# A change to a kernel

A Trainium2 kernel in Tile for eight cores. Each change is traced through the code before it is run; then its result is given, and at the end why.

## The inputs

From the reference program:

~~~python
kernel_name = 'mk_recurrent_d1_jaxref_r4_78e0d2'
~~~

The reference program's inputs, by name, type and shape, before any split over the cores:

~~~text
L0_attn_x: bfloat16 [8, 512, 512]
L0_attn_Wq: bfloat16 [512, 512]
L0_attn_Wk: bfloat16 [512, 512]
L0_attn_Wv: bfloat16 [512, 512]
L0_attn_Wo: bfloat16 [512, 512]
L0_attn_Wg1: bfloat16 [512, 32]
L0_attn_Wg2: bfloat16 [32, 512]
L0_attn_norm_weight: bfloat16 [512]
L0_ffn_gate_w: bfloat16 [16, 512]
L0_ffn_Wg: bfloat16 [16, 512, 128]
L0_ffn_Wu: bfloat16 [16, 512, 128]
L0_ffn_Wd: bfloat16 [16, 128, 512]
L0_ffn_sWg: bfloat16 [512, 128]
L0_ffn_sWu: bfloat16 [512, 128]
L0_ffn_sWd: bfloat16 [128, 512]
L0_ffn_shared_gate_w: bfloat16 [512, 1]
~~~

## The kernel

This version passes the check below. Parts that the changes do not touch are left out, as marked.

~~~python
from contextlib import ExitStack
import numpy as np
import ml_dtypes
import concourse.bass as bass
import concourse.tile as tile
from concourse import mybir
from concourse.libnrt import PhysicalAddress, logical_to_physical_core_id
from concourse.replica_groups import get_dma_mask_from_physical
BF = mybir.dt.bfloat16
F32 = mybir.dt.float32
ACT = mybir.ActivationFunctionType
ALU = mybir.AluOpType
D = 512
T = 512
H = 16
HD = 32
C = 128
# ... lines 18 to 23 stand in the diff
    bf = ml_dtypes.bfloat16
    slope = 2.0 ** (-8.0 * (np.arange(H) + 1.0) / H)
    half = HD // 2
    theta = 10000.0 ** (-2.0 * np.arange(half) / HD)
    ang = np.arange(T)[:, None] * theta[None, :]
    cos, sin = np.cos(ang), np.sin(ang)
    cos32 = np.concatenate([cos, cos], 1)
    sin32 = np.concatenate([-sin, sin], 1)
    p = np.arange(128)
    i = np.arange(C, dtype=np.float64)
    tab = {}
    tab["ident"] = np.eye(128)
    tab["ones"] = np.ones((128, 128))
# ... lines 37 to 42 stand in the diff
    tab["decq"] = np.stack([decq[4 * j + p // 32] for j in range(4)], 1).reshape(128, 4 * C)
    tab["deck"] = np.exp(-slope[None] * (C - 1.0 - i[:, None]))
    tab["mask"] = (p[:, None] // 32 == p[None] // 32).astype(np.float64)
    lam = np.exp(-slope * C)
    tab["lam"] = np.stack([lam[4 * j + p // 32] for j in range(4)], 1)
    diff = i[None, :] - i[:, None]
# ... lines 49 to 55 stand in the diff
            at += tab[k].shape[1]
        packs.append((np.concatenate([tab[k] for k in names], 1).astype(np.float32).astype(bf), off))
    return packs
def _rsqrt(nc, eng, pool, out, v, shape, steps):
# ... lines 60 to 73 stand in the diff
    x = ins["L0_attn_x"]
    packs = _tables()
    with ExitStack() as ctx:
        wp = ctx.enter_context(tc.tile_pool(name="wp", bufs=1))
        act = ctx.enter_context(tc.tile_pool(name="act", bufs=1))
        tmp = ctx.enter_context(tc.tile_pool(name="tmp", bufs=2))
        psA = ctx.enter_context(tc.tile_pool(name="psA", bufs=4, space=bass.MemoryType.PSUM))
        psM = ctx.enter_context(tc.tile_pool(name="psM", bufs=2, space=bass.MemoryType.PSUM))
        psC = ctx.enter_context(tc.tile_pool(name="psC", bufs=2, space=bass.MemoryType.PSUM))
        def bankA(shape, dt=F32):
            return psA.tile(shape, dt, name="A")
        def bankM(shape, dt=F32):
            return psM.tile(shape, dt, name="M")
        def bankC(shape, dt=F32):
            return psC.tile(shape, dt, name="C")
        xs = act.tile([128, NT, D], BF, name="xs")
        xv = x[0].rearrange("(c p) d -> p c d", p=128)
        const = {}
        def load_pack(i, eng):
            arr, off = packs[i]
            t = wp.tile(list(arr.shape), BF, name=f"pack{i}")
            eng.dma_start(out=t[:], in_=nc.inline_tensor(arr, name=f"ctab{i}")[:, :])
            for k, (a, n) in off.items():
                const[k] = t[:, a : a + n]
        def load_w(name, n):
# ... lines 99 to 110 stand in the diff
        nc.scalar.dma_start(out=gw16[:], in_=ins["L0_ffn_gate_w"][:, :])
        nc.sync.dma_start(out=xs[:, 2, :], in_=xv[:, 2, :])
# ... lines 113 to 147 stand in the diff
        rstd = act.tile([128, NT], F32, name="rstd")
        nmean = act.tile([128, NT], F32, name="nmean")
        xn = [tmp.tile([128, D], BF, name="xn", bufs=4) for _ in range(NT)]
        xT = act.tile([128, 4, T], BF, name="xT")
        xnT = act.tile([128, 4, T], BF, name="xnT")
        st = {}
        def stats(t):
            st[t] = tmp.tile([128, 6], F32, name="st", bufs=4)
            nc.vector.bn_stats(st[t][:], xs[:, t, :])
        def spread(ts):
            us = slice(ts[0], ts[-1] + 1)
            for t in ts:
                nc.vector.bn_aggr(mv[:, t, :], st[t][:])
            nc.scalar.activation(sd[:, us], mv[:, us, 1], ACT.Sqrt, bias=eps[:])
        def norm(ts):
            us = slice(ts[0], ts[-1] + 1)
            nc.vector.reciprocal(rstd[:, us], sd[:, us])
            for t in ts:
# ... lines 166 to 171 stand in the diff
            for c in range(4):
                nc.tensor.transpose(px[:, c, :], sv[:, c, :], ident)
            nc.scalar.copy(dst, px[:])
        kr = act.tile([128, NT, D], BF, name="kr")
        qr = {}
        qkT = act.tile([128, 2, 4, T], BF, name="qkT")
        qd = act.tile([128, 4, T], BF, name="qd")
        vs = act.tile([128, NT, D], BF, name="vs")
        vd = act.tile([128, 3, D], BF, name="vd")
        g1 = act.tile([HD, T], BF, name="g1")
        th = act.tile([128, NT, D], BF, name="th")
        qk = {}
        def proj(t, w):
            pp = bankA([128, D])
            for c in range(4):
                nc.tensor.matmul(pp[:], xnT[:, c, tsl[t]], w[:, c, :], start=c == 0, stop=c == 3)
            return pp
        def gate(t):
            pg = bankM([128, D])
            nc.tensor.matmul(pg[:], g1[:, tsl[t]], wg2[:], start=True, stop=True)
            nc.scalar.activation(th[:, t, :], pg[:], ACT.Tanh, scale=0.5)
        def proj_qk(t, a):
            if a == 0:
                qk[t] = tmp.tile([128, 2, D], BF, name="qks")
            nc.scalar.activation(qk[t][:, a, :], proj(t, (wq, wk)[a])[:], ACT.Silu)
        def rot(t):
            s = qk[t]
            t1 = s[:].rearrange("p q (h d) -> p (q h) d", d=HD)
            t2 = tmp.tile([128, 2 * H, 2, 16], BF, name="t2")
            sv = s[:].rearrange("p q (h a d) -> p (q h) a d", a=2, d=16)
            cosb = const["cos"][:, t * HD : (t + 1) * HD].unsqueeze(1).to_broadcast([128, 2 * H, HD])
            sk = const["sin"][:, t * HD : (t + 1) * HD].rearrange("p (a d) -> p a d", a=2)
            for a in range(2):
                nc.vector.tensor_mul(
                    t2[:, :, a, :], sv[:, :, 1 - a, :], sk[:, a, :].unsqueeze(1).to_broadcast([128, 2 * H, 16])
                )
            nc.vector.tensor_mul(t1, t1, cosb)
            qr[t] = tmp.tile([128, D], BF, name="qr")
            for a, dst in ((0, qr[t][:]), (1, kr[:, t, :])):
                hh = slice(a * H, a * H + H)
                nc.vector.tensor_add(
                    dst,
                    t1[:, hh].rearrange("p h d -> p (h d)"),
                    t2[:, hh].rearrange("p h a d -> p (h a d)"),
                )
        def qk_T(t):
            pT = bankC([128, 2, 4, 128], BF)
            for a in range(2):
                for j in range(4):
# ... lines 221 to 233 stand in the diff
                )
        gwT = act.tile([128, 4, E + 1], BF, name="gwT")
        csum = act.tile([128, E + 1], F32, name="csum")
# ... lines 237 to 249 stand in the diff
            transpose_x(xn[t][:], xnT[:, :, tsl[t]], bankC)
        def logits():
            pl = bankC([128, NT, 32])
            for t in range(NT):
                for c in range(4):
                    nc.tensor.matmul(pl[:, t, : E + 1], xT[:, c, tsl[t]], gwT[:, c, :], start=c == 0, stop=c == 3)
            for t in range(NT):
# ... lines 257 to 263 stand in the diff
                nc.vector.max_index(i8[:, t, :], m8[:, t, :], L[:, t, :E])
        ctx.enter_context(
            tc.manual_schedule(
                engines={mybir.EngineType.PE, mybir.EngineType.Activation, mybir.EngineType.DVE}
            )
        )
        nc.scalar.activation(sd[:, 0:1], eps[:], ACT.Sqrt)
        raw_T(0)
        stats(0)
        spread([0])
        stats(1)
        norm([0])
        raw_T(1)
        norm_T(0)
        pt = bankC([128, 4, E], BF)
        gv = gw16[:].rearrange("e (p c) -> e c p", c=4)
        for c in range(4):
            nc.tensor.transpose(pt[:, c, :], gv[:, c, :], ident[:E, :E])
        stats(2)
        stats(3)
        spread([1, 2, 3])
# ... lines 285 to 403 stand in the diff
                nc.scalar.activation(sg[:], pm[:, 0, :], ACT.Silu)
                hsh[t] = tmp.tile([128, F], BF, name="hsh")
                nc.vector.scalar_tensor_tensor(hsh[t][:], pm[:, 1, :], cw[:, t, 4:5], sg[:], ALU.mult, ALU.mult)
            return go
        def flip(t):
            pT = bankC([128, 4, 128], BF)
            for b in range(4):
                nc.tensor.transpose(pT[:, b, :], hs[t][:, b].rearrange("p k g -> p (k g)"), ident)
            hT[t] = tmp.tile([128, 4, 128], BF, name="hT")
            nc.scalar.copy(hT[t][:], pT[:])
        def flip_shared(t):
            pT = bankC([128, 128], BF)
            nc.tensor.transpose(pT[:], hsh[t][:], ident)
            hshT[t] = tmp.tile([128, 128], BF, name="hshT")
            nc.scalar.copy(hshT[t][:], pT[:])
        def down(t):
            def go():
                parts = 2 if t == NT - 1 else 1
                n = D // parts
                for i in range(parts):
                    cols = slice(i * n, (i + 1) * n)
                    acc = bankC([128, n])
                    for b in range(4):
                        nc.tensor.matmul_sparse(
                            acc[:], hT[t][:, b, :], tagd[:, t, :], ed[:, :, b, cols], start=b == 0, stop=False
                        )
                    nc.tensor.matmul(acc[:], hshT[t][:], swd[:, cols], start=False, stop=True)
                    gs[t, i] = tmp.tile([128, n], BF, name="gs")
                    nc.scalar.activation(gs[t, i][:], acc[:], ACT.Silu)
# ... lines 433 to 457 stand in the diff
                    units.pop(0)()
        S = act.tile([128, 3, 4, 128], BF, name="S")
        dT = const["dT"].rearrange("p (h j t) -> p h j t", h=4, j=4)
        maskb = const["mask"].unsqueeze(1).to_broadcast([128, 4, 128])
        lamb = const["lam"].unsqueeze(2).to_broadcast([128, 4, 128])
        def state(c):
            pS = bankC([128, 4, 128])
            for j in range(4):
                js = slice(j * 128, (j + 1) * 128)
                nc.tensor.matmul(pS[:, j, :], kr[:, c, js], vd[:, c, js], start=True, stop=True)
            if c == 0:
                nc.vector.tensor_mul(S[:, 0], pS[:], maskb)
            else:
# ... lines 471 to 480 stand in the diff
                    hp = slice(32 * h, 32 * h + 32)
                    nc.tensor.matmul(
                        psc[h][:, j, :], qkT[hp, 1, j, tsl[c]], qkT[hp, 0, j, tsl[c]], start=True, stop=True
                    )
            sc[c] = tmp.tile([128, 4, 4, C], BF, name="sc")
# ... lines 486 to 494 stand in the diff
                if c > 0:
                    nc.tensor.matmul(
                        po[:, j * 128 : (j + 1) * 128],
                        qd[:, j, tsl[c]],
                        S[:, c - 1, j, :],
                        start=True,
                        stop=True,
                        skip_group_check=True,
                    )
                for h in range(4):
                    hs_ = slice((4 * j + h) * HD, (4 * j + h + 1) * HD)
                    nc.tensor.matmul(
                        po[:, hs_], sc[c][:, h, j, :], vs[:, c, hs_], start=c == 0, stop=True, skip_group_check=True
                    )
            on[c] = tmp.tile([128, D], BF, name="xg")
            sq[c] = tmp.tile([128, D], BF, name="sq")
            nc.vector.scalar_tensor_tensor(on[c][:], th[:, c], 1.0, po[:], ALU.add, ALU.mult)
            nc.scalar.activation(sq[c][:], on[c][:], ACT.Square)
# ... lines 513 to 525 stand in the diff
            for j in range(4):
                nc.tensor.transpose(pT[:, j, :], ov[:, j * 128 : (j + 1) * 128], ident)
            oT[c] = tmp.tile([128, 4, 128], BF, name="oT")
            nc.scalar.copy(oT[c][:], pT[:])
        def wout(c):
            pw = bankC([128, D])
            for j in range(4):
                nc.tensor.matmul(pw[:], oT[c][:, j, :], wo[:, j, :], start=j == 0, stop=j == 3)
            nc.scalar.copy(th[:, c, :], pw[:])
            done.add(("att", c))
            if ("moe", c, 0) in done:
                final(c, 0, slice(0, D))
        ov = out.rearrange("b (c p) d -> p b c d", p=128)
        with tc.collective(replica_groups=[list(range(8))], shared_outs=[recv[:]], sems=NT + 1) as cc:
            sent = []
            def final(t, i, cols):
                if ("moe", t, i) not in done or ("att", t) not in done:
                    return
                g, n = gs[t, i], len(sent)
                nc.vector.tensor_mul(g[:], g[:], th[:, t, cols])
                nc.vector.tensor_add(xs[:, t, cols], g[:], xs[:, t, cols])
                for arm in tc.SwitchCoreId([mybir.EngineType.Pool], n=128):
                    rank = arm.logical % 8
                    dst = logical_to_physical_core_id(arm.logical - rank, arm.node_id_4, trn_type="TRN2")
                    pa = PhysicalAddress.from_phys(dst)
                    mask = get_dma_mask_from_physical(arm.pa.phys, dst)
                    if rank:
                        cc.remote_dma(
# ... lines 554 to 556 left out
                            pid=pa.pnc,
                            routing_id=pa.rid,
                            dma_engine_mask=mask,
                        )
                    else:
                        if not sent:
                            cc.wait_entry_barrier(synchronizes=[recv[:, 0, 0, :]])
                        cc.wait_inc(cc.sems[n], 3 * 16 + 4 * 8, acquire=[recv[:, :, t, cols]])
                sent.append(t)
                for arm in tc.SwitchCoreId([mybir.EngineType.SP], n=128):
# ... lines 567 to 591 stand in the diff
~~~

## The check

Each version is built for the chip and then run in the instruction-level simulator with its race detector on. The run must end, and the outputs must be finite and agree with the reference within bounds. A version can fail by a data race, a semaphore race, a deadlock, NaN or inf, wrong values, a read of memory that it has not written, or a refusal by the build. The simulator fills memory that was never written with NaN and refuses most reads of bytes that still belong to an earlier tile. Tile gives a tile its slot at its first write; tiles of one tag take their slots in the order in which the code first writes them, while other ready work may be reordered; a deadlock over slots is found when the kernel is built.

## Change 1, to the kernel above

~~~diff
--- before.py
+++ after.py
@@ -18,6 +18,7 @@
 NT = 4
 E = 16
 F = 128
+SL = 11
 def input_shard_spec():
     return {"L0_attn_x": (("core_a", "core_b", "hbm"), None, None)}
 def _tables():
@@ -37,6 +38,11 @@
     nib = np.zeros((128, 32))
     nib[p, (127 - p) // 4] = 16.0 ** ((127 - p) % 4)
     tab["nib"] = nib
+    tab["utri"] = (p[:, None] < p[None]).astype(np.float64)
+    tab["iota"] = np.tile(np.arange(128.0), (128, 1))
+    tab["thr"] = np.tile(128.0 * np.arange(8), (128, 1))
+    tab["tri"] = np.tile((np.arange(4)[None] < np.arange(4)[:, None]).astype(np.float64).reshape(1, 16), (128, 1))
+    tab["tok"] = p[:, None] + 128.0 * (np.arange(16)[None] // 4 % 2)
     tab["cos"] = cos32.reshape(NT, C, HD).transpose(1, 0, 2).reshape(C, NT * HD)
     tab["sin"] = sin32.reshape(NT, C, HD).transpose(1, 0, 2).reshape(C, NT * HD)
     decq = np.exp(-slope[:, None] * (i[None] + 1.0))
@@ -49,7 +55,7 @@
     dt = np.where(diff[None] >= 0, np.exp(-slope[:, None, None] * np.maximum(diff, 0)[None]), 0.0)
     tab["dT"] = dt.reshape(4, 4, C, C).transpose(2, 1, 0, 3).reshape(C, H * C)
     packs = []
-    for names in (["ident", "ones", "nib"], ["cos", "sin", "decq", "deck", "mask", "lam"], ["dT"]):
+    for names in (["ident"], ["ones", "nib", "utri", "iota", "thr", "tri", "tok"], ["cos", "sin", "decq", "deck", "mask", "lam"], ["dT"]):
         off, at = {}, 0
         for k in names:
             off[k] = (at, tab[k].shape[1])
@@ -60,14 +66,12 @@
     I32 = mybir.dt.int32
     y = pool.tile(shape, F32, name="rsy")
     a = pool.tile(shape, F32, name="rsa")
-    nc.vector.tensor_scalar(y[:].bitcast(I32), v.bitcast(I32), 1, None, ALU.arith_shift_right)
-    nc.vector.tensor_scalar(y[:].bitcast(I32), y[:].bitcast(I32), -1, 0x5F3759DF, ALU.mult, ALU.add)
+    yield eng.tensor_scalar(y[:].bitcast(I32), v.bitcast(I32), 1, None, ALU.arith_shift_right)
+    yield eng.tensor_scalar(y[:].bitcast(I32), y[:].bitcast(I32), -1, 0x5F3759DF, ALU.mult, ALU.add)
     for k in range(steps):
-        o = out if k == steps - 1 else y[:]
-        eng.tensor_mul(a[:], y[:], y[:])
-        eng.tensor_mul(a[:], a[:], v)
-        eng.tensor_scalar(a[:], a[:], -0.5, 1.5, ALU.mult, ALU.add)
-        eng.tensor_mul(o, a[:], y[:])
+        yield eng.tensor_mul(a[:], y[:], y[:])
+        yield eng.scalar_tensor_tensor(a[:], a[:], -0.5, v, ALU.mult, ALU.mult)
+        yield eng.scalar_tensor_tensor(out if k == steps - 1 else y[:], a[:], 1.5, y[:], ALU.add, ALU.mult)
 def kernel(tc, ins, outs):
     nc = tc.nc
     out = outs[0]
@@ -99,12 +103,15 @@
             t = wp.tile([128, 4, n], BF, name=name)
             nc.sync.dma_start(out=t[:], in_=ins[name][:, :].rearrange("(p c) n -> p c n", c=4))
             return t
-        xq = act.tile([128, 4, 4, T], BF, name="xq")
         eps = act.tile([128, 1], F32, name="eps")
         sd = act.tile([128, NT], F32, name="sd")
+        ex = act.tile([128, NT, 5, 4], BF, name="ex")
         nc.vector.memset(eps[:], 1e-5)
+        nc.gpsimd.memset(ex[:], 0.0)
         gw16 = wp.tile([E, D], BF, name="gw16")
         sgw = wp.tile([128, 4], BF, name="sgw")
+        qtag = wp.tile([128, 1], F32, name="qtag")
+        qtag_np = (17476.0 * (np.arange(128) // 32)).astype(np.float32).reshape(128, 1)
         nc.sync.dma_start(out=xs[:, 0, :], in_=xv[:, 0, :])
         load_pack(0, nc.scalar)
         nc.sync.dma_start(out=xs[:, 1, :], in_=xv[:, 1, :])
@@ -113,35 +120,38 @@
         nc.scalar.dma_start(out=xs[:, 3, :], in_=xv[:, 3, :])
         wq = load_w("L0_attn_Wq", D)
         nc.gpsimd.dma_start(out=sgw[:], in_=ins["L0_ffn_shared_gate_w"].rearrange("(p c) o -> p (c o)", c=4))
-        nc.gpsimd.memset(xq[:], 0.0)
+        load_pack(1, nc.scalar)
+        nc.gpsimd.dma_start(out=qtag[:], in_=nc.inline_tensor(qtag_np, name="qtagc")[:, :])
         wk = load_w("L0_attn_Wk", D)
-        load_pack(1, nc.sync)
         wv = load_w("L0_attn_Wv", D)
+        load_pack(2, nc.sync)
         wg1 = load_w("L0_attn_Wg1", HD)
         wg2 = wp.tile([HD, D], BF, name="wg2")
         nc.sync.dma_start(out=wg2[:], in_=ins["L0_attn_Wg2"][:, :])
-        eg = wp.tile([128, 4, 4, 4, F], BF, name="eg")
-        eu = wp.tile([128, 4, 4, 4, F], BF, name="eu")
-        ed = wp.tile([128, 4, 4, D], BF, name="ed")
-        def load_e(dst, name):
-            for j in range(4):
-                src = ins[name][4 * j : 4 * j + 4].rearrange("r (q g c) f -> g r q (c f)", q=4, c=4)
-                nc.sync.dma_start(out=dst[32 * j : 32 * j + 32].rearrange("g r q c f -> g r q (c f)"), in_=src)
-        load_e(eg, "L0_ffn_Wg")
-        load_pack(2, nc.sync)
+        eg = wp.tile([128, E, 4, F], BF, name="eg")
+        eu = wp.tile([128, E, 4, F], BF, name="eu")
+        for e in range(0, E, 2):
+            for dst, name in ((eg, "L0_ffn_Wg"), (eu, "L0_ffn_Wu")):
+                nc.sync.dma_start(
+                    out=dst[:, e : e + 2].rearrange("p e c f -> p e (c f)"),
+                    in_=ins[name][e : e + 2].rearrange("e (p c) f -> p e (c f)", c=4),
+                )
+        load_pack(3, nc.sync)
+        nw = wp.tile([128, 4], BF, name="nw")
+        nc.sync.dma_start(out=nw[:], in_=ins["L0_attn_norm_weight"].rearrange("(j p) -> p j", p=128))
         wo = wp.tile([128, 4, D], BF, name="wo")
         nc.sync.dma_start(out=wo[:], in_=ins["L0_attn_Wo"][:, :].rearrange("(j p) n -> p j n", p=128))
-        nw = wp.tile([128, 4], BF, name="nw")
-        nc.sync.dma_start(out=nw[:], in_=ins["L0_attn_norm_weight"].rearrange("(j p) -> p j", p=128))
-        load_e(eu, "L0_ffn_Wu")
         sw = wp.tile([128, 4, 2, F], BF, name="sw")
         nc.sync.dma_start(out=sw[:, :, 0], in_=ins["L0_ffn_sWg"].rearrange("(p c) n -> p c n", c=4))
         nc.sync.dma_start(out=sw[:, :, 1], in_=ins["L0_ffn_sWu"].rearrange("(p c) n -> p c n", c=4))
         swd = wp.tile([F, D], BF, name="swd")
         nc.sync.dma_start(out=swd[:], in_=ins["L0_ffn_sWd"][:, :])
+        ed = wp.tile([128, 4, 4, D], BF, name="ed")
         for j in range(4):
             src = ins["L0_ffn_Wd"][4 * j : 4 * j + 4].rearrange("r (b g) d -> g r b d", g=32)
             nc.sync.dma_start(out=ed[32 * j : 32 * j + 32], in_=src)
+        xrow = [nc.dram_tensor(f"xrow{h}", [256, D], BF) for h in range(2)]
+        hrow = [nc.dram_tensor(f"hrow{h}", [SL * 128, F], BF) for h in range(2)]
         ident = const["ident"]
         tsl = [slice(t * 128, (t + 1) * 128) for t in range(NT)]
         mv = act.tile([128, NT, 2], F32, name="mv")
@@ -166,6 +176,7 @@
                 nc.vector.tensor_scalar(
                     xn[t][:], xs[:, t, :], mv[:, t, 0:1], rstd[:, t : t + 1], ALU.subtract, ALU.mult
                 )
+                nc.gpsimd.dma_start(out=xrow[t // 2][t % 2 * 128 : t % 2 * 128 + 128, :], in_=xn[t][:])
         def transpose_x(src, dst, bank):
             px = bank([128, 4, 128], BF)
             sv = src.rearrange("t (p c) -> t c p", c=4)
@@ -221,13 +232,13 @@
                     nc.tensor.transpose(pT[:, a, j, :], (qr[t][:], kr[:, t, :])[a][:, j * 128 : (j + 1) * 128], ident)
             nc.scalar.copy(qkT[:, :, :, tsl[t]], pT[:])
             if t > 0:
-                nc.gpsimd.tensor_mul(
+                nc.vector.tensor_mul(
                     qd[:, :, tsl[t]], qkT[:, 0, :, tsl[t]], const["decq"].rearrange("p (j t) -> p j t", j=4)
                 )
         def proj_v(t):
             nc.scalar.copy(vs[:, t, :], proj(t, wv)[:])
             if t < 3:
-                nc.gpsimd.tensor_mul(
+                nc.vector.tensor_mul(
                     vd[:, t, :].rearrange("p (h d) -> p h d", d=HD),
                     vs[:, t, :].rearrange("p (h d) -> p h d", d=HD),
                     const["deck"].unsqueeze(2).to_broadcast([128, H, HD]),
@@ -237,13 +248,173 @@
         L = act.tile([128, NT, E + 1], F32, name="L")
         m8 = act.tile([128, NT, 8], F32, name="m8")
         i8 = act.tile([128, NT, 8], mybir.dt.uint32, name="i8")
+        I32, U16 = mybir.dt.int32, mybir.dt.uint16
+        AX = mybir.AxisListType.X
         dv = act.tile([128, NT, 4], F32, name="dv")
         sm = act.tile([128, NT], F32, name="sm")
         cw = act.tile([128, NT, 5], F32, name="cw")
-        ef = act.tile([128, NT, 4], BF, name="ef")
-        R = act.tile([128, NT * 4, 32], BF, name="R")
-        tagk = act.tile([128, NT, 4, 32], mybir.dt.uint16, name="tagk")
-        tagd = act.tile([128, NT, 32], mybir.dt.uint16, name="tagd")
+        ef = act.tile([128, NT, 4], F32, name="ef")
+        gf = act.tile([128, NT, 4], F32, name="gf")
+        e4 = act.tile([128, NT, 4], F32, name="e4")
+        oh = act.tile([128, NT, 4, 4], BF, name="oh")
+        big = act.tile([128, 2, 4, 8], F32, name="big")
+        tgl = act.tile([128, 2, 4], F32, name="tgl")
+        prod = act.tile([128, 2, 4, 4], F32, name="prod")
+        bs = act.tile([128, 2, 4], F32, name="bs")
+        posg = act.tile([128, NT, 4], F32, name="posg")
+        sl = act.tile([128, NT, 4, 4], F32, name="sl")
+        slot = act.tile([128, NT, 4], I32, name="slot")
+        tli = act.tile([128, 16], I32, name="tli")
+        psi = act.tile([128, 16], I32, name="psi")
+        tlf = act.tile([128, 16], F32, name="tlf")
+        psf = act.tile([128, 16], F32, name="psf")
+        oht = act.tile([128, 16, SL], BF, name="oht")
+        info = act.tile([128, 16, 2, SL], BF, name="info")
+        ohp = act.tile([128, 16, 128], BF, name="ohp")
+        gidx = act.tile([128, 2, SL], I32, name="gidx")
+        e4s = act.tile([128, 2, SL], BF, name="e4s")
+        R = act.tile([128, 2 * SL, 32], BF, name="R")
+        Rd = act.tile([128, 16, 32], BF, name="Rd")
+        ge = act.tile([1, 2, SL, 3], F32, name="ge")
+        gr = act.tile([1, 2, SL], F32, name="gr")
+        goff = act.tile([1, 2, SL], I32, name="goff")
+        tags = act.tile([128, 2 * SL, 32], U16, name="tags")
+        tagd = act.tile([128, NT, 32], U16, name="tagd")
+        xg = {}
+        def select():
+            nc.vector.tensor_copy(ef[:], i8[:, :, :4])
+            nc.vector.tensor_scalar(gf[:], ef[:], 4.0, None, ALU.is_ge)
+            nc.vector.scalar_tensor_tensor(gf[:], ef[:], 8.0, gf[:], ALU.is_ge, ALU.add)
+            nc.vector.scalar_tensor_tensor(gf[:], ef[:], 12.0, gf[:], ALU.is_ge, ALU.add)
+            nc.vector.tensor_tensor(
+                oh[:],
+                gf[:].unsqueeze(3).to_broadcast([128, NT, 4, 4]),
+                const["iota"][:, :4].unsqueeze(1).unsqueeze(1).to_broadcast([128, NT, 4, 4]),
+                ALU.is_equal,
+            )
+            for k in range(4):
+                nc.vector.tensor_add(ex[:, :, k + 1, :], ex[:, :, k, :], oh[:, :, k, :])
+            pcnt = bankC([128, 24])
+            for t in range(NT):
+                o = pcnt[:, 4 * t : 4 * t + 4]
+                nc.tensor.matmul(o, const["utri"], ex[:, t, 4, :], start=True, stop=t % 2 == 0)
+                if t % 2:
+                    nc.tensor.matmul(o, const["ones"], ex[:, t - 1, 4, :], start=False, stop=True)
+            for h in range(2):
+                for u in range(2):
+                    nc.tensor.matmul(
+                        pcnt[:, 16 + 4 * h : 20 + 4 * h], const["ones"], ex[:, 2 * h + u, 4, :], start=u == 0, stop=u == 1
+                    )
+            nc.vector.tensor_tensor(
+                big[:].rearrange("p h g m -> p (h g) m"),
+                pcnt[:, 16:24].unsqueeze(2).to_broadcast([128, 8, 8]),
+                const["thr"].unsqueeze(1).to_broadcast([128, 8, 8]),
+                ALU.is_gt,
+            )
+            nc.vector.tensor_reduce(tgl[:], big[:], AX, ALU.add)
+            nc.vector.tensor_mul(
+                prod[:],
+                tgl[:].unsqueeze(2).to_broadcast([128, 2, 4, 4]),
+                const["tri"].rearrange("p (g h) -> p g h", g=4).unsqueeze(1).to_broadcast([128, 2, 4, 4]),
+            )
+            nc.vector.tensor_reduce(bs[:], prod[:], AX, ALU.add)
+            for h in range(2):
+                nc.vector.scalar_tensor_tensor(
+                    posg[:, 2 * h : 2 * h + 2, :],
+                    bs[:, h, :].unsqueeze(1).to_broadcast([128, 2, 4]),
+                    128.0,
+                    pcnt[:, 8 * h : 8 * h + 8].rearrange("p (u g) -> p u g", u=2),
+                    ALU.mult,
+                    ALU.add,
+                )
+            nc.vector.tensor_add(sl[:], ex[:, :, :4, :], posg[:].unsqueeze(2).to_broadcast([128, NT, 4, 4]))
+            nc.vector.tensor_mul(sl[:], sl[:], oh[:])
+            with nc.allow_low_precision("slot numbers are small integers"):
+                nc.vector.tensor_reduce(slot[:], sl[:], AX, ALU.add)
+            sf = slot[:].rearrange("p t k -> p (t k)")
+            nc.vector.tensor_scalar(psi[:], sf, 127, None, ALU.bitwise_and)
+            nc.vector.tensor_scalar(tli[:], sf, 7, None, ALU.arith_shift_right)
+            nc.vector.tensor_copy(psf[:], psi[:])
+            nc.vector.tensor_copy(tlf[:], tli[:])
+            nc.vector.scalar_tensor_tensor(e4[:], gf[:], -4.0, ef[:], ALU.mult, ALU.add)
+        def invert():
+            nc.vector.tensor_tensor(
+                oht[:],
+                tlf[:].unsqueeze(2).to_broadcast([128, 16, SL]),
+                const["iota"][:, :SL].unsqueeze(1).to_broadcast([128, 16, SL]),
+                ALU.is_equal,
+            )
+            for b, w in ((0, const["tok"]), (1, e4[:].rearrange("p t k -> p (t k)"))):
+                nc.vector.tensor_mul(info[:, :, b, :], oht[:], w.unsqueeze(2).to_broadcast([128, 16, SL]))
+            pinv = bankC([128, 2, 2, SL])
+            for a in range(16):
+                nc.vector.tensor_scalar(ohp[:, a, :], const["iota"], psf[:, a : a + 1], None, ALU.is_equal)
+                nc.tensor.matmul(pinv[:, a // 8], ohp[:, a, :], info[:, a], start=a % 8 == 0, stop=a % 8 == 7)
+                if a % 8 == 7:
+                    h = a // 8
+                    nc.vector.tensor_copy(gidx[:, h, :], pinv[:, h, 0, :])
+                    nc.vector.tensor_copy(e4s[:, h, :], pinv[:, h, 1, :])
+                    for i in range(SL):
+                        n = h * SL + i
+                        xg[n] = tmp.tile([128, D], BF, name="xgr", bufs=12)
+                        nc.gpsimd.indirect_dma_start(
+                            out=xg[n][:],
+                            out_offset=None,
+                            in_=xrow[h][:, :],
+                            in_offset=bass.IndirectOffsetOnAxis(ap=gidx[:, h, i : i + 1], axis=0),
+                        )
+        def tag_rows():
+            nc.vector.tensor_mul(
+                R[:],
+                const["nib"].unsqueeze(1).to_broadcast([128, 2 * SL, 32]),
+                e4s[:].rearrange("p h i -> p (h i)").unsqueeze(2).to_broadcast([128, 2 * SL, 32]),
+            )
+            nc.vector.tensor_mul(
+                Rd[:],
+                const["nib"].unsqueeze(1).to_broadcast([128, 16, 32]),
+                ef[:].rearrange("p t k -> p (t k)").unsqueeze(2).to_broadcast([128, 16, 32]),
+            )
+            nc.vector.tensor_tensor(
+                ge[:],
+                const["iota"][0:1, :SL].unsqueeze(1).unsqueeze(3).to_broadcast([1, 2, SL, 3]),
+                bs[0:1, :, 1:4].unsqueeze(2).to_broadcast([1, 2, SL, 3]),
+                ALU.is_ge,
+            )
+            nc.vector.tensor_reduce(gr[:], ge[:], AX, ALU.add)
+            nc.vector.tensor_scalar(goff[:], gr[:], 4.0, None, ALU.mult)
+        def tag_cols():
+            for h in range(2):
+                hs_ = slice(h * SL, h * SL + SL)
+                pt = bankC([128, SL, 32])
+                nc.tensor.matmul(
+                    pt[:].rearrange("p a i -> p (a i)"),
+                    const["ones"],
+                    R[:, hs_].rearrange("p a i -> p (a i)"),
+                    start=True,
+                    stop=True,
+                )
+                nc.vector.tensor_scalar(tags[:, hs_], pt[:], qtag[:], None, ALU.add)
+            pr = bankC([128, NT, 4, 32])
+            nc.tensor.matmul(
+                pr[:].rearrange("p t k i -> p (t k i)"),
+                const["ones"],
+                Rd[:].rearrange("p a i -> p (a i)"),
+                start=True,
+                stop=True,
+            )
+            for k in range(4):
+                kp = slice(32 * k, 32 * k + 32)
+                nc.vector.tensor_copy(tagd[kp], pr[kp, :, k, :])
+        def weights():
+            nc.vector.tensor_sub(dv[:], m8[:, :, :4], m8[:, :, 0:1].to_broadcast([128, NT, 4]))
+            nc.vector.tensor_mul(dv[:], dv[:], rstd[:].unsqueeze(2).to_broadcast([128, NT, 4]))
+            nc.vector.tensor_mul(cw[:, :, 4], L[:, :, E], rstd[:])
+            nc.scalar.activation(dv[:], dv[:], ACT.Exp)
+            nc.scalar.activation(cw[:, :, 4], cw[:, :, 4], ACT.Tanh, scale=0.5)
+            nc.vector.tensor_scalar(cw[:, :, 4], cw[:, :, 4], 0.5, 0.5, ALU.mult, ALU.add)
+            nc.vector.tensor_reduce(sm[:], dv[:], AX, ALU.add)
+            nc.vector.reciprocal(sm[:], sm[:])
+            nc.vector.tensor_mul(cw[:, :, :4], dv[:], sm[:].unsqueeze(2).to_broadcast([128, NT, 4]))
         def raw_T(t):
             transpose_x(xs[:, t, :], xT[:, :, tsl[t]], bankA)
         def norm_T(t):
@@ -257,7 +428,6 @@
                 nc.vector.scalar_tensor_tensor(
                     L[:, t, :], csum[:], nmean[:, t : t + 1], pl[:, t, : E + 1], ALU.mult, ALU.add
                 )
-            nc.vector.tensor_mul(L[:], L[:], rstd[:].unsqueeze(2).to_broadcast([128, NT, E + 1]))
             for t in range(NT):
                 nc.vector.max(m8[:, t, :], L[:, t, :E])
             for t in range(NT):
@@ -285,119 +455,110 @@
         raw_T(2)
         raw_T(3)
         norm([1, 2, 3])
+        nc.vector.tensor_scalar(nmean[:], mv[:, :, 0], -1.0, None, ALU.mult)
         proj_qk(0, 0)
         norm_T(1)
-        proj_qk(0, 1)
-        norm_T(2)
         nc.vector.tensor_copy(gwT[:, :, :E], pt[:])
         nc.vector.tensor_copy(gwT[:, :, E : E + 1], sgw[:].unsqueeze(2))
         pc = bankC([128, E + 1])
         for c in range(4):
             nc.tensor.matmul(pc[:], const["ones"], gwT[:, c, :], start=c == 0, stop=c == 3)
         nc.vector.tensor_copy(csum[:], pc[:])
-        nc.vector.tensor_scalar(nmean[:], mv[:, :, 0], -1.0, None, ALU.mult)
+        proj_qk(0, 1)
+        logits()
+        norm_T(2)
         proj_qk(1, 0)
         proj_qk(1, 1)
+        norm_T(3)
+        proj_qk(2, 0)
+        select()
+        proj_qk(2, 1)
+        proj_v(0)
+        proj_v(1)
+        invert()
         rot(0)
-        norm_T(3)
-        for q in range(4):
-            qp = slice(32 * q, 32 * q + 32)
-            nc.gpsimd.tensor_copy(xq[qp, q, :, :], xnT[qp, :, :])
-        proj_qk(2, 0)
-        proj_qk(2, 1)
+        proj_qk(3, 0)
+        proj_qk(3, 1)
+        tag_rows()
         rot(1)
         qk_T(0)
-        proj_qk(3, 0)
-        proj_qk(3, 1)
-        logits()
-        rot(2)
-        qk_T(1)
-        rot(3)
         pg1 = bankM([HD, T])
         for c in range(4):
             nc.tensor.matmul(pg1[:], wg1[:, c, :], xnT[:, c, :], start=c == 0, stop=c == 3)
         nc.scalar.copy(g1[:], pg1[:])
-        proj_v(0)
-        nc.vector.tensor_copy(ef[:], i8[:, :, :4])
-        nc.vector.tensor_mul(
-            R[:],
-            const["nib"].unsqueeze(1).to_broadcast([128, NT * 4, 32]),
-            ef[:].rearrange("p t k -> p (t k)").unsqueeze(2).to_broadcast([128, NT * 4, 32]),
-        )
-        qk_T(2)
-        proj_v(1)
+        proj_v(2)
+        tag_cols()
+        rot(2)
+        qk_T(1)
         gate(0)
         gate(1)
-        proj_v(2)
-        qk_T(3)
-        pr = bankC([128, NT, 4, 32])
-        nc.tensor.matmul(
-            pr[:].rearrange("p t k i -> p (t k i)"),
-            const["ones"],
-            R[:].rearrange("p a i -> p (a i)"),
-            start=True,
-            stop=True,
-        )
-        nc.vector.tensor_copy(tagk[:], pr[:])
-        for k in range(4):
-            kp = slice(32 * k, 32 * k + 32)
-            nc.vector.tensor_copy(tagd[kp], tagk[kp, :, k, :])
-        nc.vector.tensor_sub(dv[:], m8[:, :, :4], m8[:, :, 0:1].to_broadcast([128, NT, 4]))
         proj_v(3)
+        rot(3)
+        qk_T(2)
         gate(2)
         gate(3)
+        qk_T(3)
+        weights()
         nwf = act.tile([128, 4], F32, name="nwf")
         nc.vector.tensor_copy(nwf[:], nw[:])
         for j in range(4):
-            nc.vector.tensor_scalar(wo[:, j, :], wo[:, j, :], nwf[:, j : j + 1], None, ALU.mult)
-        nc.scalar.activation(dv[:], dv[:], ACT.Exp)
-        nc.scalar.activation(cw[:, :, 4], L[:, :, E], ACT.Tanh, scale=0.5)
-        nc.vector.tensor_scalar(cw[:, :, 4], cw[:, :, 4], 0.5, 0.5, ALU.mult, ALU.add)
-        nc.vector.tensor_reduce(sm[:], dv[:], mybir.AxisListType.X, ALU.add)
-        nc.vector.reciprocal(sm[:], sm[:])
-        nc.vector.tensor_mul(cw[:, :, :4], dv[:], sm[:].unsqueeze(2).to_broadcast([128, NT, 4]))
+            nc.scalar.mul(wo[:, j, :], wo[:, j, :], nwf[:, j : j + 1])
         recv = act.tile([128, 7, NT, D], BF, name="recv")
         hs = {}
-        hsh = {}
-        units = []
+        hsh, hg, xgT = {}, {}, {}
+        gs, hT, hshT = {}, {}, {}
         done = set()
-        live = {}
-        gs, hT, hshT = {}, {}, {}
-        def half(t, k, w):
-            def go():
-                if w == 0 and k == 0:
-                    hs[t] = tmp.tile([128, 4, 4, 32], BF, name="hs")
-                lone = t == NT - 1 and k > 1 and w == 1
-                if k % 2 == 0 or lone:
-                    live[w] = bankM([128, 2, F])
-                pm, n = live[w], 0
-                src, k0 = (eg, eu)[w], k - k % 2
-                for q in range(4):
-                    for c in range(4):
-                        nc.tensor.matmul_sparse(
-                            pm[:, k % 2, :],
-                            xq[:, q, c, tsl[t]],
-                            tagk[:, t, k, :],
-                            src[:, :, q, c, :],
-                            start=n == 0,
-                            stop=n == 15,
+        goffs = nc.values_load_multi_w_load_instructions(
+            goff[:].rearrange("p h i -> p (h i)"), engines=(mybir.EngineType.PE,), min_val=0, max_val=E - 4
+        )[1]
+        def slot_T(i):
+            px = bankC([128, 4, 128], BF)
+            sv = xg[i][:].rearrange("t (p c) -> t c p", c=4)
+            for c in range(4):
+                nc.tensor.transpose(px[:, c, :], sv[:, c, :], ident)
+            xgT[i] = tmp.tile([128, 4, 128], BF, name="xgT")
+            (nc.scalar.copy, nc.vector.tensor_copy)[i % 2](xgT[i][:], px[:])
+        def slot_unit(i):
+            h, l = divmod(i, SL)
+            if i == 0:
+                slot_T(0)
+            if i + 1 < 2 * SL:
+                slot_T(i + 1)
+            pm = bankM([128, 2, F])
+            for w, src in enumerate((eg, eu)):
+                for c in range(4):
+                    nc.tensor.matmul_sparse(
+                        pm[:, w, :],
+                        xgT[i][:, c, :],
+                        tags[:, i, :],
+                        src[:, bass.ds(goffs[i], 4), c, :],
+                        start=c == 0,
+                        stop=c == 3,
+                    )
+            sg = tmp.tile([128, F], BF, name="sg")
+            nc.scalar.activation(sg[:], pm[:, 0, :], ACT.Silu)
+            hr = tmp.tile([128, F], BF, name="hr", bufs=3)
+            nc.vector.tensor_mul(hr[:], pm[:, 1, :], sg[:])
+            nc.sync.dma_start(out=hrow[h][l * 128 : (l + 1) * 128, :], in_=hr[:])
+            if l == SL - 1:
+                for t in (2 * h, 2 * h + 1):
+                    hg[t] = tmp.tile([128, 4, F], BF, name="hg", bufs=4)
+                    for k in range(4):
+                        nc.gpsimd.indirect_dma_start(
+                            out=hg[t][:, k, :],
+                            out_offset=None,
+                            in_=hrow[h][:, :],
+                            in_offset=bass.IndirectOffsetOnAxis(ap=slot[:, t, k : k + 1], axis=0),
                         )
-                        n += 1
-                if k % 2 == 0 and not lone:
-                    return
-                if w == 0:
-                    live["sg"] = tmp.tile([128, 2, F], BF, name="sg")
-                    nc.scalar.activation(live["sg"][:], pm[:], ACT.Silu)
-                else:
-                    for i in (k % 2,) if lone else range(2):
-                        sv, pv = (a.rearrange("p (b g) -> p b g", g=32) for a in (live["sg"][:, i, :], pm[:, i, :]))
-                        nc.vector.scalar_tensor_tensor(
-                            hs[t][:, :, k0 + i, :], pv, cw[:, t, k0 + i : k0 + i + 1], sv, ALU.mult, ALU.mult
-                        )
-            return go
+        def weigh(t):
+            hs[t] = tmp.tile([128, 4, 4, 32], BF, name="hs")
+            for k in range(4):
+                nc.vector.tensor_scalar(
+                    hs[t][:, :, k, :], hg[t][:, k, :].rearrange("p (b g) -> p b g", g=32), cw[:, t, k : k + 1], None, ALU.mult
+                )
         def shared(t):
             def go():
-                pm = (bankC if t == NT - 1 else bankM)([128, 2, F])
+                pm = bankM([128, 2, F])
                 for c in range(4):
                     nc.tensor.matmul(pm[:], xnT[:, c, tsl[t]], sw[:, c], start=c == 0, stop=c == 3)
                 sg = tmp.tile([128, F], BF, name="sgs")
@@ -433,25 +594,7 @@
                     done.add(("moe", t, i))
                     final(t, i, cols)
             return go
-        def flips(t):
-            def go():
-                flip(t)
-                flip_shared(t)
-            return go
-        for t in range(NT):
-            last = t == NT - 1
-            own = [half(t, 0, 0), half(t, 1, 0), half(t, 0, 1), half(t, 1, 1)]
-            if t:
-                own.insert(1, flips(t - 1))
-                own.insert(3, down(t - 1))
-            if not last:
-                own.append(shared(t))
-            own += [half(t, 2, 0), half(t, 3, 0)]
-            if last:
-                own.append(shared(t))
-            own += [half(t, 2, 1), half(t, 3, 1)]
-            units += own
-        units += [flips(NT - 1), down(NT - 1)]
+        units = [lambda i=i: slot_unit(i) for i in range(2 * SL)]
         def fill(n):
             for _ in range(n):
                 if units:
@@ -471,10 +614,11 @@
                 a = tmp.tile([128, 4, 128], F32, name="sa", bufs=1)
                 b = tmp.tile([128, 4, 128], F32, name="sb", bufs=1)
                 nc.vector.tensor_mul(b[:], pS[:], maskb)
-                nc.gpsimd.tensor_mul(a[:], S[:, c - 1], lamb)
+                nc.vector.tensor_mul(a[:], S[:, c - 1], lamb)
                 nc.vector.tensor_add(S[:, c], a[:], b[:])
         sc, on, sq, oT = {}, {}, {}, {}
-        def scores(c):
+        def scores(c, steps=()):
+            steps = iter(steps)
             psc = [bankA([128, 4, C]) for _ in range(4)]
             for j in range(4):
                 for h in range(4):
@@ -486,9 +630,13 @@
             for h in range(4):
                 if h < 2:
                     nc.vector.tensor_mul(sc[c][:, h], psc[h][:], dT[:, h])
-                    continue
-                nc.scalar.copy(sc[c][:, h], psc[h][:])
-                (nc.vector, nc.gpsimd)[h - 2].tensor_mul(sc[c][:, h], sc[c][:, h], dT[:, h])
+                else:
+                    nc.scalar.copy(sc[c][:, h], psc[h][:])
+                    nc.vector.tensor_mul(sc[c][:, h], sc[c][:, h], dT[:, h])
+                for _ in range(3):
+                    next(steps, None)
+            for _ in steps:
+                pass
         def mix(c):
             po = bankC([128, D])
             for j in range(4):
@@ -513,13 +661,11 @@
         def rms(c):
             v = tmp.tile([128, H], F32, name="ms")
             rr = tmp.tile([128, H], BF, name="rr")
-            nc.vector.tensor_reduce(
-                v[:], sq[c][:].rearrange("p (h d) -> p h d", d=HD), mybir.AxisListType.X, ALU.add
-            )
-            nc.vector.tensor_scalar(v[:], v[:], 1.0 / HD, 4e-6, ALU.mult, ALU.add)
-            _rsqrt(nc, nc.gpsimd, tmp, rr[:], v[:], [128, H], 2)
-            xg = on[c][:].rearrange("p (h d) -> p h d", d=HD)
-            nc.gpsimd.tensor_mul(xg, xg, rr[:].unsqueeze(2).to_broadcast([128, H, HD]))
+            yield nc.vector.tensor_reduce(v[:], sq[c][:].rearrange("p (h d) -> p h d", d=HD), AX, ALU.add)
+            yield nc.vector.tensor_scalar(v[:], v[:], 1.0 / HD, 4e-6, ALU.mult, ALU.add)
+            yield from _rsqrt(nc, nc.vector, tmp, rr[:], v[:], [128, H], 2)
+            xg_ = on[c][:].rearrange("p (h d) -> p h d", d=HD)
+            yield nc.vector.tensor_mul(xg_, xg_, rr[:].unsqueeze(2).to_broadcast([128, H, HD]))
         def flip_o(c):
             pT = bankC([128, 4, 128], BF)
             ov = on[c][:]
@@ -567,25 +713,30 @@
                     if arm.logical % 8 == 0:
                         nc.sync.dma_start(out=ov[:, 0, t, cols], in_=xs[:, t, cols])
                         nc.sync.dma_start(out=ov[:, 1:8, t, cols], in_=recv[:, :, t, cols])
+            def close(t):
+                weigh(t)
+                flip(t)
+                flip_shared(t)
+                down(t)()
             scores(0)
             fill(2)
             state(0)
             for c in range(NT):
                 mix(c)
-                fill(1)
+                fill(2)
                 if c < 3:
-                    scores(c + 1)
-                rms(c)
-                fill(2)
-                if 0 < c:
-                    flip_o(c - 1)
+                    scores(c + 1, rms(c))
+                else:
+                    for _ in rms(c):
+                        pass
                 if c < 2:
                     state(c + 1)
+                fill(2)
+                flip_o(c)
                 fill(1)
-                if 0 < c:
-                    wout(c - 1)
-            fill(2)
-            flip_o(3)
-            fill(1)
-            wout(3)
+                wout(c)
             fill(100)
+            for t in range(NT):
+                shared(t)()
+            for t in range(NT):
+                close(t)
~~~

### Trace

1. The diff, hunk by hunk.
 - `SL = 11` is added. Tables `utri`, `iota`, `thr`, `tri`, `tok` are added, and the packs go from three to four.
 - `_rsqrt` becomes a generator on `eng`, three instructions per Newton step.
 - `xq` is dropped. `ex` and `qtag` are added. `eg`/`eu` become [128, E, 4, F]. DRAM `xrow`, `hrow` are added.
 - `norm` stores `xn` to `xrow`. Several Pool multiplies move to DVE.
 - `select`, `invert`, `tag_rows`, `tag_cols`, `weights` are added with their tiles. The rstd scaling of `L` moves into `weights`.
 - The prologue order changes, and PE loads `goffs`.
 - `half` is replaced by `slot_T`, `slot_unit` (bankC, bankM, tags `xgr`, `xgT`, `sg`, `hr`, `hg`) and `weigh`.
 - `units` now holds only the 22 slot units. `shared` always takes bankM.
 - `scores` takes the `rms` steps. `close(t)` is added. The main loop ends with four `shared(t)()` and then four `close(t)`.

2. Slot count. Each half has 256 tokens with 4 choices, so 1024 entries in 4 expert groups. The sum of ceil(n_g/128) is at most 8 + 3 = 11, which equals `SL`. `thr` runs 0..896, so `big` summed over 8 columns gives ceil(n/128) up to 8. Slot numbers reach at most 1407, inside the 1408 rows of `hrow`. This closes.

3. Prefix sums. `utri[p, m]` is p < m, and `lhsT.T @ rhs` gives the count of earlier tokens. For odd t the `ones` matmul with `start=False` adds tile t-1, immediately after its own start, so no other `first_mm` clears the bits between the two. `tri[g, h]` is h < g, so `bs` is the exclusive sum of tiles. `posg` is 128*bs plus the prefix, and `ex[:, :, k]` adds the token's own earlier choices in the same group. The positions are distinct.

4. Inversion. `pinv` runs group a=0..7, then 8..15, each with one start. Values of `tok` reach 255, exact in bf16. Does the start at a=8 spoil half 0? It clears bits and not data, as the Trainium skill's PSUM page states, and half 0 is complete by then. Unused rows produce index 0 and e4 0, which are legal. `gr` counts bases not above i, so it is 0..3 and `goff` is 0..12, within `max_val=E - 4`.

5. Tags. `qtag` is 0x4444 times the quadrant. The largest sum is 0xCCCC + 0x3333 = 0xFFFF, which fits U16. A nibble becomes 4q + e4, so quadrant q reads its own quadrant at r = e4 of the four experts from `goffs[i]`. This fits the old meaning, in which expert 4j + r lay in quadrant j at r, and `eg` now holds rows (p c) of every expert on all partitions. `pt` in `tag_cols` is 11*32*4 = 1408 bytes, inside one 2048-byte bank. `tagd[kp]` is filled from `pr[kp]` for all four quadrants.

6. Logits. `L` without rstd keeps its order, since rstd is positive. `weights` applies rstd to `dv` and to column E before Exp and Tanh. `nmean` is written from all of `mv` after `norm([1, 2, 3])` and before `logits`. The first writers precede the reads.

7. `_rsqrt` algebra: a = y*y, then a*(-0.5)*v, then (a + 1.5)*y. That is the same Newton step. `rms` yields 2 + 2 + 6 + 1 = 11 instructions. `scores` calls `next` 12 times and then drains, so all are emitted before `flip_o(c)`.

8. `xgr` has 12 buffers for 22 gathers. Gather 12 needs the slot of `xg[0]`, freed by `slot_T(0)`. `slot_T(0)` needs gather 0, `ident` and a C bank, none of which comes from a later gather. With i from 0 to 21, `slot_T(i + 1)` frees the slots in order. Closed by the `xg[i]` read in `slot_T`.

9. `hg` has `bufs=4` for four tiles, all taken by units 10 and 21, so the late reads in `weigh` are covered. `hr` with 3 buffers is freed by its store DMA.

10. The DRAM round trips go from the `xrow` store to the gather and from the `hrow` store to the gather. The Trainium skill's DMA page says that two DMAs are not ordered by sharing a queue, so a completion wait is needed. Whether the builder follows a `nc.dram_tensor` the way it follows tiles is not in the printed lines, so this stays open and is not used for the verdict.

11. The tail. Fills take 2 before the loop and 2 + 2 + 1 per trip, which is 2 + 20 = 22, so `fill(100)` finds nothing left. Then `for t in range(NT): shared(t)()` runs, and only afterwards `for t in range(NT): close(t)`. Which tiles stay alive between the two loops? Each `shared(t)` ends with `hsh[t] = tmp.tile([128, F], BF, name="hsh")`, written by `nc.vector.scalar_tensor_tensor(hsh[t][:], ...)`. That call gives no `bufs`, and the pool is `tmp` with `bufs=2`. Four `hsh` tiles thus share two slots.

12. By hand:
 - `shared(0)`: `hsh[0]` takes slot 0.
 - `shared(1)`: `hsh[1]` takes slot 1.
 - `shared(2)`: the DVE write of `hsh[2]` needs slot 0, hence the end of every access to `hsh[0]`.

 The only reader of `hsh[0]` is `nc.tensor.transpose(pT[:], hsh[t][:], ident)` in `flip_shared(0)`, called from `close(0)`. Can PE reach it first? `close(0)` calls `weigh(0)`, `flip(0)`, `flip_shared(0)`. On PE, `flip(0)` precedes `flip_shared(0)`, and it transposes `hs[0]`. `hs[0]` is written by `weigh(0)`, whose `nc.vector.tensor_scalar` instructions are traced after the `hsh[2]` and `hsh[3]` writes.

13. Could the scheduler reorder its way out? `tc.manual_schedule` names PE, Activation and DVE, so those three keep program order. The cycle is: DVE write of `hsh[2]` waits for PE `flip_shared(0)`; PE `flip_shared(0)` stands behind `flip(0)`; `flip(0)` waits for DVE `weigh(0)`; DVE `weigh(0)` stands behind the `hsh[2]` write. No unseen line lies in the cycle. The old order was different: `flips(t - 1)` stood early in tile t's units, before `shared(t)`, so at most two `hsh` tiles were alive.

14. Other tags there: `sgs` is read inside the same `shared`, and the bankM tile of `shared(0)` is freed by its own ACT and DVE reads, so neither adds to the cycle. `gs`, `hT`, `hshT` and `hs` are taken and used within one `close`.

15. Weighing. The routing arithmetic, indices and tags hold. The DRAM ordering is unsettled and would show only in a run. The slot cycle on `hsh` is certain on any schedule that honours the manual order, and slot deadlocks are found at build time, before a simulated race or value could show. The forecast is that the build stops on a deadlock over the two `hsh` slots.

Verdict before the run: it deadlocks (chance of passing: 4 in 100).

### Result

The version was refused by the build.

~~~text
ValueError: Not enough space for pool "tmp" with 59.3125 kb per partition, max_allocated=0 in MemoryType.SB. There was 48.1875 kb per partition left
Pool allocated at kernel.py:99
~~~

## Trying a fix

Pool `tmp` asks for 59.3125 kb; 48.1875 kb remain after `wp` and `act`. Tags times bufs in `tmp` sum to 60736 bytes, exactly that; `xgr` (12 x 1024), `hg` and `xgT` were added without giving anything back. A repair must find 11392 bytes. Tiles with disjoint lifetimes can share tags: `sc` with `qks`, `hs` with `qr`, `hT` with `oT` (8192 together), and `ohp` with the dead `xT` (4096). Two hidden cycles are mended too. Steps 12 and 13 name the `hsh` one. Also, `proj_qk(2, 0)` waits on ACT for the `qks` slot that `rot(0)` frees, while `rot(0)` stands on DVE behind `proj_v(0)`'s multiply, whose ACT copy stands behind that wait. Moving `rot(0)` ahead of `proj_v(0)` breaks this cycle.

~~~diff
--- before.py
+++ after.py
@@ -271,5 +271,5 @@
         oht = act.tile([128, 16, SL], BF, name="oht")
         info = act.tile([128, 16, 2, SL], BF, name="info")
-        ohp = act.tile([128, 16, 128], BF, name="ohp")
+        ohp = act.tile([128, 16, 128], BF, name="xT")
         gidx = act.tile([128, 2, SL], I32, name="gidx")
         e4s = act.tile([128, 2, SL], BF, name="e4s")
@@ -473,9 +473,9 @@
         proj_qk(2, 0)
         select()
+        rot(0)
         proj_qk(2, 1)
         proj_v(0)
         proj_v(1)
         invert()
-        rot(0)
         proj_qk(3, 0)
         proj_qk(3, 1)
@@ -552,5 +552,5 @@
                         )
         def weigh(t):
-            hs[t] = tmp.tile([128, 4, 4, 32], BF, name="hs")
+            hs[t] = tmp.tile([128, 4, 4, 32], BF, name="qr")
             for k in range(4):
                 nc.vector.tensor_scalar(
@@ -571,5 +571,5 @@
             for b in range(4):
                 nc.tensor.transpose(pT[:, b, :], hs[t][:, b].rearrange("p k g -> p (k g)"), ident)
-            hT[t] = tmp.tile([128, 4, 128], BF, name="hT")
+            hT[t] = tmp.tile([128, 4, 128], BF, name="oT")
             nc.scalar.copy(hT[t][:], pT[:])
         def flip_shared(t):
@@ -627,5 +627,5 @@
                         psc[h][:, j, :], qkT[hp, 1, j, tsl[c]], qkT[hp, 0, j, tsl[c]], start=True, stop=True
                     )
-            sc[c] = tmp.tile([128, 4, 4, C], BF, name="sc")
+            sc[c] = tmp.tile([128, 4, 4, C], BF, name="qks")
             for h in range(4):
                 if h < 2:
@@ -739,4 +739,3 @@
             for t in range(NT):
                 shared(t)()
-            for t in range(NT):
                 close(t)
~~~

The pool falls to 51.3125 kb and the room rises to 52.1875 kb, leaving 896 bytes. Every shared slot is released by an access earlier in manual engine order: `rot` before `scores`, `qk_T` and `wout` before `close`, `logits` before `invert`. At most one `hsh` tile is live. What remains open is the ordering of the `xrow` and `hrow` round trips in DRAM, and the 22 offsets loaded by PE; either could show once allocation succeeds. Chance of passing: 62 in 100.

The patched version passed the check.

The run confirms that the four tag changes free enough room and that the version passes, though the patched version was not run on a chip. The patch cures the shortage. Neither cycle mend was run alone. "without giving anything back" is false: `sg` shrank by 512 bytes over its two buffers, and `act` gave up `xq`, 16384 bytes. `rot(0)` now precedes `invert()`, and the grouped `shared` calls are given up. Fewer `xgr` buffers could save part of the space, but not all of it: even a single buffer would give back only 11264 of the 11392 bytes.

## Why change 1 failed

The deciding rule is that a pool reserves, per partition, buffers times the largest tile for each tag, whatever the lifetimes, and the sum must fit what the other pools leave. Before the change `tmp` had no `xgr`, `hr`, `hg` or `xgT`, which is 19200 bytes less, and a larger `sg`; it came to 42048 bytes.

The traced code also holds two slot cycles, which no run showed. Their rule is that a write waiting for a slot must not stand, in manual engine order, ahead of work that the slot's last reader needs. The earlier code kept it: `rot(0)` came before `proj_qk(2, 0)`, and `flips(t - 1)` came before `shared(t)` in the list of units.

On a chip. The build refuses this version, so no program exists and nothing reaches a chip.

The trace in hindsight. No step added up SBUF. Step 1 listed the new tables, tags and tiles, but the later steps tested arithmetic, PSUM use, DMA ordering and slot order, never SBUF bytes; step 8 took "`xgr` has 12 buffers" without counting its 12288 bytes.

The printed shapes sufficed. At 32-byte padding, `wp` is about 78144 bytes and `act` about 85344. With `tmp` at 60736 that makes 224224, against roughly 212992 usable, the Trainium skill's 208 KiB figure.

Steps 11 to 13 found an `hsh` cycle. It follows from the printed order but no run showed it, since the space refusal came instead; the patched version removes it by pairing `shared(t)()` with `close(t)`.

The trace did not visit the similar cycle over `qks`, which the patched version removes by placing `rot(0)` right after `select()`. Step 15's claim that the build would stop on a deadlock was wrong about which refusal is met first. Step 10 rightly left the DRAM ordering open; the patched version kept those lines and passed the check.

To carry over. When a change adds multi-buffered tags and many persistent tiles, sum buffers times bytes per partition for every pool against the usable SBUF before weighing slot deadlocks.
